# A change to a kernel

A Trainium2 kernel in raw Bass. Each change is traced through the code before it is run; then its result is given, and at the end why.

## The inputs

The reference program's inputs, by name, type and shape:

~~~text
x: float32 [12500, 128]
src: int32 [200000]
dst: int32 [200000]
edge_weight1: float32 [200000, 1]
L0_gnn_W1: float32 [256, 256]
L0_gnn_b1: float32 [256]
L0_gnn_W2: float32 [512, 128]
L0_gnn_b2: float32 [128]
L1_gnn_W_in: float32 [128, 128]
L1_gnn_b_in: float32 [128]
L1_gnn_Wq: float32 [2, 128, 128]
L1_gnn_bq: float32 [2, 128]
L1_gnn_Wk: float32 [2, 128, 128]
L1_gnn_bk: float32 [2, 128]
L1_gnn_Wv: float32 [2, 128, 128]
L1_gnn_bv: float32 [2, 128]
L1_gnn_We: float32 [2, 1, 128]
L1_gnn_Wskip: float32 [2, 128, 128]
L1_gnn_bskip: float32 [2, 128]
L1_gnn_Wbeta: float32 [2, 384, 1]
L1_gnn_bn_gamma: float32 [2, 128]
L1_gnn_bn_beta: float32 [2, 128]
~~~

## The kernel

This version passes the check below. Parts that the changes do not touch are left out, as marked.

~~~python
from contextlib import ExitStack, contextmanager
import concourse.bass as bass
from concourse import mybir
ALU = mybir.AluOpType
ACT = mybir.ActivationFunctionType
# ... lines 6 to 11 stand in the diff
D = 128
HID = 256
HEADS = 4
C = D // HEADS
# ... lines 16 to 18 left out
NB = -(-N // P)
NP = NB * P
CH = 32
GR = 4
KG = CH // GR
STEPS = -(-(-(-E // P) + NB - 1) // (P)) * P
STEPS = STEPS if STEPS % (2 * CH) == 0 else STEPS + CH
NC_ = STEPS // CH
PAIRS = NC_ // 2
# ... lines 28 to 33 stand in the diff
QW = D + HEADS
AW = HEADS * (C + 2)
MW = D + 1
RING = 2 * CH
# ... lines 38 to 41 left out
GROUPS = TILES // GR
RG = RING // GR
SB = RG * GR
LAPS, REST = divmod(GROUPS, 2 * RG)
EARLY = 8
SUM_BANKS = 4
# ... lines 48 to 50 left out
class Chain:
    def __init__(self, eng, sem):
        self.eng, self.sem, self.base, self.n = eng, sem, 0, 0
    def link(self, ins):
        self.n += 1
        ins.then_inc(self.sem, 1)
        self.eng.wait_ge(self.sem, self.base + self.n)
    def mark(self, ins):
        self.n += 1
        ins.then_inc(self.sem, 1)
        return self.n
    def need(self, mark):
        self.eng.wait_ge(self.sem, self.base + mark)
# ... lines 64 to 72 left out
def room(nc, phase):
    with ExitStack() as ctx:
        def sb(name, shape, dt=F32):
            return ctx.enter_context(nc.sbuf_tensor(f"{phase}_{name}", shape, dt))
        def psum(name, shape):
            return ctx.enter_context(nc.psum_tensor(f"{phase}_{name}", shape, F32))
        sems = []
        def sem(name):
            sems.append(nc.alloc_semaphore(f"{phase}_{name}"))
            return sems[-1]
        yield sb, psum, sem
# ... lines 84 to 87 left out
def bc(ap, dim, shape):
    return ap.unsqueeze(dim).to_broadcast(shape)
def declare(nc, t, ctx):
    def dram(name, shape, dt=F32):
# ... lines 92 to 97 stand in the diff
    t.slot_d = dram("ring_place_of_step", [STEPS], I32)
    t.bank_d = dram("bank_of_step", [STEPS], I32)
    t.end_d = dram("last_step_group_of_block", [NB], I32)
    t.need_d = dram("tile_group_of_step", [STEPS], I32)
    t.last_d = dram("step_group_of_last_use", [STEPS], I32)
    t.step_d = dram("step_records", [STEPS, HK])
# ... lines 104 to 112 left out
    t.kv_d = dram("key_value", [NP, 2 * D])
# ... lines 114 to 122 left out
def declare_sums(nc, t, ctx):
    t.acc = ctx.enter_context(nc.sbuf_tensor("sums", [P, NB * AW], F32))
def setup_phase(nc, t, x, edge_rows, last_dst):
    with room(nc, "setup") as (sb, psum, sem):
# ... lines 127 to 146 left out
        endi = sb("endi", [P, 1], I32)
        endg = sb("endg", [P, 1], I32)
        tval = sb("tval", [SJ, P])
        tcap = sb("tcap", [SJ, P])
        tci = sb("tci", [SJ, P], I32)
        bi = sb("bi", [SJ, P], I32)
# ... lines 153 to 158 stand in the diff
        df = sb("df", [P, SJ, P])
        sf = sb("sf", [P, SJ, P])
        rel = sb("rel", [P, SJ, P])
# ... lines 162 to 169 left out
        both = sb("both", [P, SJ])
# ... lines 171 to 174 left out
        psR = psum("ps_rows", [P, 512])
# ... lines 176 to 179 left out
        rows_in = [sem(f"rows_in{n}") for n in range(len(HALVES))]
        dst_ready, pen_step, rel_ready, pen_ready, srec_ready, turned, copied, tables_out, chain_v = (
# ... lines 182 to 184 left out
        with nc.Block() as block:
            @block.sync
            def _(sp):
                with nc.allow_non_contiguous_dma("small tables"):
                    sp.dma_start(lastd[:, :], last_dst.partition_broadcast(P)).then_inc(last_in, 16)
                    sp.dma_start(lastr[:, :], last_dst.rearrange(by_row, p=P)).then_inc(last_in, 16)
                    norm.sync(sp)
                    sp.wait_ge(rows_ready, 1)
# ... lines 193 to 198 stand in the diff
                    places = t.place_d.rearrange("(j a) (b e) -> (a b) j e", a=P // CH, e=P)
                    for n, (lo, hi) in enumerate(HALVES):
                        sp.wait_ge(rel_ready, n + 1)
                        sp.dma_start(places[:, lo:hi, :], rel[:, lo:hi, :]).then_inc(tables_out, 16)
                        sp.wait_ge(pen_ready, n + 1)
                        sp.dma_start(t.pen_d.rearrange("(j p) w -> p j w", p=P)[:, lo:hi, :], pen[:, lo:hi, :]).then_inc(tables_out, 16)
                        sp.wait_ge(copied, hi)
                        sp.dma_start(t.edge_d[:, :, P * lo:P * hi], erec[:, :, P * lo:P * hi]).then_inc(tables_out, 16)
                        sp.dma_start(t.src_d[:, P * lo:P * hi], srec_i[:, P * lo:P * hi]).then_inc(tables_out, 16)
# ... lines 208 to 214 stand in the diff
                pool.iota(part[:, :], [[0, 1]], 0, 1, allow_small_or_imprecise_dtypes=True).then_inc(iotas, 1)
                pool.iota(hv[:, :], [[1, HEADS * CH]], 0, -CH, allow_small_or_imprecise_dtypes=True).then_inc(iotas, 1)
                pool.iota(sval[:, :], [[P, SJ]], 0, 1, allow_small_or_imprecise_dtypes=True).then_inc(iotas, 1)
                pool.iota(svalm[:, :], [[P, SJ]], -1, 1, allow_small_or_imprecise_dtypes=True).then_inc(iotas, 1)
                pool.iota(first[:, :], [[P, SJ]], 1 - NB, 0, allow_small_or_imprecise_dtypes=True).then_inc(iotas, 1)
# ... lines 220 to 224 left out
                for n, (lo, hi) in enumerate(HALVES):
                    for j in range(lo, hi):
                        pool.indirect_dma_start(rec[:, j, :], None, edge_rows,
                                                bass.IndirectOffsetOnAxis(ap=ti[:, j:j + 1], axis=0)).then_inc(rows_in[n], 16)
                for n, (lo, hi) in enumerate(HALVES):
                    part_of = [P, hi - lo, P]
                    pool.wait_ge(dst_ready, n + 1)
                    pool.tensor_tensor(pen[:, lo:hi, 1:P], df[:, lo:hi, 1:P], df[:, lo:hi, 0:P - 1], ALU.subtract).then_inc(pen_step, 1)
                    pool.tensor_tensor(pen[:, lo:hi, P + 1:2 * P + 1], df[:, lo:hi, :],
                                       df[:, lo:hi, 0:1].to_broadcast(part_of), ALU.subtract).then_inc(pen_step, 1)
                    pool.tensor_tensor(pen[:, lo:hi, 2 * P + 1:3 * P + 1], df[:, lo:hi, :],
                                       df[:, lo:hi, P - 1:P].to_broadcast(part_of), ALU.subtract).then_inc(pen_step, 1)
            @block.vector
            def _(dve):
# ... lines 239 to 252 left out
                def count(out, j, lo, hi, against, op):
# ... lines 254 to 261 left out
                dve.sem_inc(cols_ready, 1)
# ... lines 263 to 269 left out
                link(dve.tensor_copy(lastuse[:, :], finf[:, :]))
                link(dve.tensor_scalar(lastuse[:, :], lastuse[:, :], GR.bit_length() - 1, None, ALU.arith_shift_right))
                dve.wait_ge(rows_turned, 1)
# ... lines 273 to 278 stand in the diff
                dve.sem_inc(rows_ready, 1)
                link(dve.tensor_scalar(below[:, :], bfull[:, :], part[:, 0:1], 0.0, ALU.is_le, ALU.add, accum_out=upto[:, :]))
                link(dve.tensor_tensor(ended[:, :], upto[:, :], part[:, :], ALU.add))
# ... lines 282 to 284 left out
                def records(n):
# ... lines 286 to 290 left out
                    dve.sem_inc(dst_ready, 1)
# ... lines 292 to 297 left out
                    dve.sem_inc(rel_ready, 1)
# ... lines 299 to 331 left out
            def _(pe):
                pe.wait_ge(cols_ready, 1)
                pe.transpose(psR[0:SJ, 0:P], tf[:, :], t.ident[:, :])
                pe.transpose(psR[0:SJ, P:2 * P], bf[:, :], t.ident[:, :]).then_inc(rows_turned, 1)
# ... lines 336 to 344 left out
            def _(act):
# ... lines 346 to 351 left out
                act.sem_inc(norm.h_ready, 2)
# ... lines 353 to 376 left out
    last = NG // 2 - 1
# ... lines 378 to 384 left out
class Norm:
# ... lines 386 to 392 left out
    def moments(self, dve, chain, x, h):
# ... lines 394 to 396 left out
        dve.sem_inc(self.go_aggr, 1)
# ... lines 398 to 401 left out
    def coefficients(self, dve, chain, n, h):
# ... lines 403 to 405 left out
        dve.sem_inc(self.ln_ready, 1)
# ... lines 407 to 459 left out
class OwnHidden:
    def __init__(self, t, w1, b1, sb, psum, sem):
# ... lines 462 to 494 left out
    def load(self, act, turn):
        n, h, g = turn
        act.dma_start(self.hb[:, h, :, :], block_rows(self.t.h_d)[:, bass.ds(n * 2, 2), :]).then_inc(self.h_in[h], 16)
# ... lines 498 to 524 left out
class OwnOutput:
    def __init__(self, t, w2, b2, sb, psum, sem):
# ... lines 527 to 540 left out
    def tensor(self, pe, turn):
# ... lines 542 to 545 left out
        if not (isinstance(n, int) and n >= SPANS):
# ... lines 547 to 549 left out
            for j in range(2):
                at = self.ps[:, D * j:D * j + D]
# ... lines 552 to 555 left out
    def load(self, act, turn):
        n, h, g = turn
        act.dma_start(self.gb[:, h, :, :], self.t.g_d.rearrange("c p n -> p c n")[:, :, bass.ds(n * SPAN, SPAN)]).then_inc(self.g_in[h], 16)
    def scalar(self, act, turn):
# ... lines 560 to 563 left out
        if not (isinstance(n, int) and n >= SPANS):
# ... lines 565 to 571 left out
            act.dma_start(block_rows(self.t.r_d)[:, bass.ds(n * 2, 2), :], self.out[:, h, :, :]).then_inc(self.stored[h], 16)
# ... lines 573 to 575 left out
def sage_edges(nc, t, table, src_cols, tag, own, weight, bias):
    with room(nc, tag) as (sb, psum, sem):
        own = own(t, weight, bias, sb, psum, sem)
        msg = sb("msg", [P, RING * MW])
        sel = sb("sel", [P, RING, P])
        src = sb("src", [P, 2, SB], I32)
        rel = sb("rel", [P, STEPS])
        slot = sb("slot", [1, STEPS], I32)
        bank = sb("bank", [1, STEPS], I32)
        need = sb("need", [1, STEPS // EARLY], I32)
# ... lines 586 to 589 left out
        ones_set, rel_in, slot_in, need_in, ends_in, last_in, go_p = (
            sem(k) for k in ("ones_set", "rel_in", "slot_in", "need_in", "ends_in", "last_in", "go_p"))
        src_in = [sem(f"src_in{b}") for b in range(2)]
        gathered = [sem(f"gathered{k}") for k in range(RG)]
        place_free, tiles_in, away_ready, sel_built, sel_ready, sums_ready, bank_free, chain_v = (
            sem(k) for k in ("place_free", "tiles_in", "away_ready", "sel_built", "sel_ready", "sums_ready", "bank_free", "chain_v"))
        with nc.Block() as block:
            @block.sync
            def _(sp):
                def load_src(b, n):
                    sp.dma_start(src[:, b, :], src_cols[:, bass.ds(n * SB, SB)]).then_inc(src_in[b], 16)
# ... lines 601 to 603 left out
                def half_lap(half, first):
                    for k in range(RG):
                        landed(k, half)
                        if k >= BEHIND or not first:
                            last = sp.value_load(lastuse[0:1, bass.ds(half * RG + (k - BEHIND), 1)],
                                                 min_val=0, max_val=STEPS // GR - 1)
# ... lines 610 to 658 left out
            def _(act):
                def release(c, k):
                    top = act.value_load(newest[0:1, bass.ds(c * KG + k, 1)], min_val=0, max_val=NB - 1)
                    if k % (EARLY // GR) == 0:
                        tiles = act.value_load(need[0:1, bass.ds(c * (CH // EARLY) + k * GR // EARLY, 1)],
                                               min_val=0, max_val=GROUPS - 1)
# ... lines 665 to 678 left out
                def chunk(n, h, used):
                    for k in range(KG):
                        release(n, k)
                        build(n + 1, 1 - h, k, used)
# ... lines 683 to 721 left out
            def _(pe):
# ... lines 723 to 729 left out
                def chunk_sums(g, h):
                    c2 = g * 4 + 2 * h
                    for k in range(KG):
                        q = k // (KG // 2)
                        if k % (KG // 2) == 0:
                            at = loaded(places, slot, (c2 + q) * (CH // 2), RING - 1)
                            to = loaded(banks, bank, (c2 + q) * (CH // 2), SUM_BANKS - 1)
# ... lines 737 to 754 left out
def sage_dense(nc, t, w1, w2):
    with room(nc, "sage_dense") as (sb, psum, sem):
# ... lines 757 to 761 left out
        both = sb("both", [P, 2, GN])
# ... lines 763 to 773 left out
        with nc.Block() as block:
            @block.sync
            def _(sp):
                def load(n):
                    if n >= 2:
                        sp.wait_ge(both_ready, 2 * n - 2)
                    sp.dma_start(own[:, n % 2, :, :], nodes(t.u_d, n)).then_inc(own_in[n % 2], 16)
# ... lines 781 to 888 left out
    for lo, name in ((0, "q"), (QW, "k"), (QW + D, "v")):
# ... lines 890 to 899 left out
def output_project(nc, t, a):
    with room(nc, "output") as (sb, psum, sem):
# ... lines 902 to 918 left out
        half = sb("half", [P, 2, GB])
# ... lines 920 to 923 left out
        kv = sb("kv", [P, 2, GB, 2 * D])
# ... lines 925 to 941 left out
        with nc.Block() as block:
            @block.sync
            def _(sp):
                def load(n):
                    if n >= 3:
                        sp.wait_ge(z_ready, n - 2)
                        sp.wait_ge(exp_done, n - 2)
                    sp.dma_start(y[:, n % 3, :, :], block_rows(t.r_d)[:, n * GB:(n + 1) * GB, :]).then_inc(r_in[n % 3], 16)
# ... lines 950 to 956 left out
                for i in range(NG + 2):
# ... lines 958 to 966 left out
                    if 0 <= i - 2 < NG:
                        n = i - 2
                        sp.wait_ge(qkv_ready, 4 * n + 4)
                        sp.dma_start(block_rows(t.kv_d)[:, n * GB:(n + 1) * GB, :], kv[:, n % 2, :, :]).then_inc(kv_out[n % 2], 16)
# ... lines 971 to 976 left out
            def _(pool):
                chain = Chain(pool, chain_p)
                link = chain.link
                def mean(n):
                    pool.tensor_tensor(z_of(n), z_of(n), bc(per_block(t.inv, n), 2, [P, GB, D]), ALU.mult).then_inc(mean_ready, 1)
# ... lines 982 to 1004 left out
            def _(dve):
# ... lines 1006 to 1028 left out
                def take(n, part):
                    lo, hi = QUADS[part]
                    ps = psP[:, 2 * (part % 2):2 * (part % 2) + hi - lo, :]
                    rows = t.qreg[:, n * GB * QW:(n + 1) * GB * QW].rearrange("p (j w) -> p j w", w=QW)[:, lo:hi, :]
# ... lines 1033 to 1096 left out
            def _(act):
                def exponentials(n, lo, hi):
# ... lines 1099 to 1101 left out
                    for j in range(lo, hi):
                        at = n * GB + j
# ... lines 1104 to 1107 left out
                def apply(n):
# ... lines 1109 to 1111 left out
                    for j in range(GB):
                        at = n * GB + j
# ... lines 1114 to 1138 left out
                    if 0 <= i - 1 < NG:
                        enter(i - 1)
                act.wait_ge(exp_done, NG)
# ... lines 1142 to 1155 stand in the diff
        kv = sb("kv", [P, RING, 2 * D])
        sel = sb("sel", [P, SELG, GR, P])
        selT = sb("selT", [P, SELG, GR * P])
        place = sb("place", [P, 2, 2 * GR * P])
# ... lines 1160 to 1166 stand in the diff
        qwe = sb("qwe", [P, HEADS, CH])
        fwd = sb("fwd", [HR, P])
        run = sb("run", [HR, P])
        top = sb("top", [HR, P])
        below = sb("below", [HR, P])
        expo = sb("expo", [HR, P])
# ... lines 1173 to 1176 left out
        picked = sb("picked", [HR, 2, CH])
        side = sb("side", [HR, 2])
        newtop = sb("newtop", [HEADS, 1])
        drop = sb("drop", [HEADS, 1])
        fac = sb("fac", [HEADS, 1])
        facm = sb("facm", [HEADS, HEADS])
# ... lines 1183 to 1201 stand in the diff
            sem(k) for k in ("rows_ready", "ends_ready", "ends_summed", "sides_ready", "sides_spread", "drop_ready",
# ... lines 1203 to 1211 stand in the diff
            return kv[:, h * CH + k * GR:h * CH + k * GR + GR, :]
        with nc.Block() as block:
# ... lines 1214 to 1220 stand in the diff
                                 .partition_broadcast(P)).then_inc(place_in[q % 2], 16)
                for g in range(PAIRS):
                    for h in range(2):
                        c = g * 2 + h
                        sp.wait_ge(scored, c + 1)
                        sp.dma_start(src[:, h, :], t.src_d[:, bass.ds(c * CH, CH)]).then_inc(src_in[h], 16)
                        sp.wait_ge(wd_used, c + 1)
# ... lines 1228 to 1235 stand in the diff
                        places(c, h, g, 2)
                        sp.wait_ge(rel_used, c + 1)
                        sp.dma_start(rel[:, h, :], t.edge_d[:, 0, bass.ds(c * CH, CH)]).then_inc(rel_in[h], 16)
# ... lines 1239 to 1263 stand in the diff
                def multiply(a, k):
                    c, h, g = a
                    keys = slots(h, k)[:, :, 0:D].rearrange("p (b s) d -> p b s d", s=2)
                    dve.wait_ge(q_ready, KG * c + k + 1 + SELG)
                    dve.wait_ge(gathered[h * KG + k], 16 * GR * g + 16 * GR)
                    return mark(dve.tensor_tensor(keys, query(k)[:, :, :, 0:D], keys, ALU.mult))
# ... lines 1270 to 1274 left out
                def edge_term(a, k):
                    c, h, g = a
                    if k == 0:
                        dve.wait_ge(wd_in[h], 96 * g + 96)
                    w = wd[:, h, 0, k * GR:k * GR + GR].rearrange("p (b s) -> p b s", s=2)
                    dve.tensor_tensor(qwe[:, :, k * GR:k * GR + GR].rearrange("p h (b s) -> p b s h", s=2),
                                      query(k)[:, :, :, D:QW], bc(w, 3, [P, 2, 2, HEADS]), ALU.mult).then_inc(q_used, 1)
                def scores(a, k):
                    m = multiply(a, k)
                    edge_term(a, k)
                    need(m)
                    score_sum(a, k)
                def weigh(b, k):
                    c, h, g = b
# ... lines 1289 to 1305 stand in the diff
                    return mark(dve.tensor_tensor(values, values, bc(rescale[:, :], 2, [P, HEADS, C]), ALU.mult))
                def softmax(b, fill):
# ... lines 1308 to 1314 stand in the diff
                    dve.tensor_tensor(near, near, bc(wd[:, h, 1, :], 1, [P, HEADS, CH]), ALU.add).then_inc(scored, 1)
                    fill(0)
                    dve.wait_ge(rows_ready, c + 1)
                    m = mark(dve.tensor_tensor_scan(fwd[:, :], pen[:, h, 0:P], rows, -BIG, ALU.add, ALU.max))
                    need(m)
                    m = mark(dve.tensor_tensor_scan(run[:, ::-1], pen[:, h, P:0:-1], fwd[:, ::-1], -BIG, ALU.add, ALU.max))
# ... lines 1321 to 1333 left out
                    dve.tensor_tensor(sides[:, 1, :], fromright[:, 1:CH + 1], step[2], ALU.add).then_inc(sides_ready, 1)
                    need(m1)
                    m = mark(dve.tensor_tensor(newtop[:, :], fromright[:, 0:1], sides[:, 0, 0:1], ALU.max))
                    need(m)
                    m = mark(dve.tensor_tensor(drop[:, :], fromleft[:, 0:1], newtop[:, :], ALU.subtract))
# ... lines 1339 to 1345 stand in the diff
                    need(m)
                    m = mark(dve.tensor_reduce(side[:, :], picked[:, :, :], AX_X, ALU.add))
                    need(m)
                    m = mark(dve.scalar_tensor_tensor(top[:, :], pen[:, h, P + 1:2 * P + 1], side[:, 0:1], run[:, :],
# ... lines 1350 to 1354 left out
                    dve.tensor_tensor(below[:, :], rows, top[:, :], ALU.subtract).then_inc(below_ready, 1)
# ... lines 1356 to 1363 left out
                    dve.tensor_copy(mine[:, :, DEN:DEN + HEADS], p)
                    dve.tensor_tensor(mine[:, :, DEN + HEADS:D], p, bc(wd[:, h, 0, :], 2, [P, CH, HEADS]), ALU.mult)
                    m = mark(dve.tensor_scalar(rescale[:, :], psFac, 1.0, None, ALU.add))
                    need(m)
                    dve.sem_inc(wd_used, 1)
# ... lines 1369 to 1409 stand in the diff
                for g in range(PAIRS - 1):
                    stages(chunk(g + 1, 0), chunk(g, 1))
                    stages(chunk(g + 1, 1), chunk(g + 1, 0))
                stages(None, chunk(PAIRS - 1, 1))
# ... lines 1414 to 1430 stand in the diff
                    pe.wait_ge(q_used, KG * c + k + 1)
                    for i in range(GR):
                        last = pe.matmul(psQ[:, 2 * (k % 2) + i // 2, (i % 2) * QW:(i % 2) * QW + QW],
# ... lines 1434 to 1451 stand in the diff
                    pe.wait_ge(scored, c + 1 + 2)
                    pe.sem_inc(go_t, 1)
                    pe.transpose(rows, score[:, h, :, :].rearrange("p h t -> p (h t)"), t.ident[:, :]).then_inc(rows_ready, 1)
                    if a is not None:
                        queries(a, 1, at)
                    pe.wait_ge(ends_ready, c + 1)
                    pe.sem_inc(go_t, 1)
                    pe.matmul(psEnds[:, 0:CH], ends[:, 0, :], t.tsel[:, :], start=True, stop=True)
                    pe.matmul(psEnds[:, CH:2 * CH], ends[:, 1, :], t.tsel[:, :], start=True, stop=True).then_inc(ends_summed, 1)
                    pe.wait_ge(sides_ready, c + 1)
                    pe.sem_inc(go_t, 1)
                    pe.matmul(psSides, t.hselT[:, :], sides[:, :, :].rearrange("p s t -> p (s t)"),
# ... lines 1464 to 1481 stand in the diff
                for k in range(KG):
                    if k == KG // 2:
                        at = blocks_of(chunk(0, 0), 1)
                    queries(chunk(0, 0), k, at)
                queries(chunk(0, 1), 0, blocks_of(chunk(0, 1), 0))
# ... lines 1487 to 1494 left out
            def _(act):
                act.sem_inc(place_used, 2)
                act.sem_inc(rel_used, 2)
                def select(b, k):
# ... lines 1499 to 1505 stand in the diff
                                       scale=-1.0).then_inc(away_ready, 1)
# ... lines 1507 to 1513 stand in the diff
                    q = k // 2
                    if k % 2 == 0:
                        act.wait_ge(place_in[q % 2], 32 * c + (16 * (q // 2) + 16))
                    act.wait_ge(q_ready, KG * c + k + 1)
                    act.activation(selT[:, k % SELG, :], place[:, q % 2, (k % 2) * GR * P:(k % 2 + 1) * GR * P], ACT.Abs,
                                   bias=t.minus[:, 0:1]).then_inc(awayT_ready, 1)
                    act.wait_ge(awayT_ready, KG * c + k + 1)
                    if k % 2 == 1:
                        act.sem_inc(place_used, 1)
                    act.activation(selT[:, k % SELG, :], selT[:, k % SELG, :], ACT.Relu, bias=1.0,
                                   scale=-1.0).then_inc(selT_ready, 1)
                def stages(a, b, following):
# ... lines 1526 to 1531 left out
                    if a is not None:
                        select_turned(a, 5)
                    select(b, 3)
                    act.wait_ge(drop_ready, c + 1)
                    act.activation(fac[:, :], drop[:, :], ACT.Exp).then_inc(fac_exp, 1)
# ... lines 1537 to 1546 stand in the diff
                    select_turned(chunk(0, 0), k)
                for k in range(SELG):
                    select_turned(chunk(0, 1), k)
                stages(chunk(0, 1), chunk(0, 0), chunk(1, 0))
                with act.Fori(0, PAIRS - 2) as g:
# ... lines 1552 to 1556 left out
def conv_after(nc, t, layer, a, out):
    final = layer == LAYERS - 1
    with room(nc, f"after{layer}") as (sb, psum, sem):
# ... lines 1560 to 1573 left out
        kv = work[:, :, :].rearrange("p (b k) n -> p b (k n)", b=2).rearrange("p b (j d) -> p b j d", j=GB)
        wide = sb("wide", [P, GB, HEADS, C])
# ... lines 1576 to 1611 left out
        with nc.Block() as block:
            @block.sync
            def _(sp):
                def load(n):
                    sp.dma_start(hT[:, columns(n)], t.hT_d[:, columns(n)]).then_inc(h_in[n], 16)
# ... lines 1617 to 1636 left out
                else:
                    for i in range(NG + 1):
# ... lines 1639 to 1641 left out
                        if i >= 1:
                            n = i - 1
                            sp.wait_ge(qkv_ready, 4 * n + 4)
                            sp.dma_start(rows_of(t.kv_d, n), kv[:, n % 2, :, :]).then_inc(stored[n % 2], 16)
# ... lines 1646 to 1649 left out
            def _(dve):
                chain = Chain(dve, chain_v)
                link = chain.link
                def front(n):
# ... lines 1654 to 1660 left out
                    dve.tensor_tensor(made[:, n % 2, :, :, :], g[:, :, 2 * HEADS:AW].rearrange("p j (h c) -> p j h c", h=HEADS),
                                      bc(r, 3, full4), ALU.mult).then_inc(front_ready, 1)
                def gated(n):
                    dve.wait_ge(gate_ready, n + 1)
                    dve.tensor_tensor(xrT[:, n % 3, :], xrT[:, n % 3, :], outT[:, n % 3, :], ALU.subtract).then_inc(dif_done, 1)
# ... lines 1666 to 1678 left out
                dve.tensor_copy(wall[:, :, :], bc(wcols[:, :], 2, [P, 2, P])).then_inc(w_ready, 1)
# ... lines 1680 to 1696 left out
                dve.tensor_tensor(shift[:, :], beta[:, :], shift[:, :], ALU.subtract).then_inc(shift_ready, 1)
# ... lines 1698 to 1700 left out
                def take(n, part):
                    lo, hi = QUADS[part]
                    banks = psP[:, 2 * (part % 2):2 * (part % 2) + hi - lo, :]
                    rows = t.qreg[:, n * GB * QW:(n + 1) * GB * QW].rearrange("p (j w) -> p j w", w=QW)[:, lo:hi, :]
# ... lines 1705 to 1730 left out
            def _(pool):
                chain = Chain(pool, chain_p)
                def weigh(n):
                    pool.wait_ge(front_ready, 2 * n + 2)
                    if n >= 1:
                        pool.wait_ge(out_ready, n)
                    chain.link(pool.tensor_tensor(wide[:, :, :, :], bc(edge[:, n % 2, :, :], 3, full4),
                                                  bc(web[:, :].rearrange("p (h c) -> p h c", h=HEADS), 1, full4), ALU.mult))
                    pool.tensor_tensor(made[:, n % 2, :, :, :], made[:, n % 2, :, :, :], wide[:, :, :, :],
                                       ALU.add).then_inc(out_ready, 1)
# ... lines 1741 to 1757 left out
            def _(pe):
# ... lines 1759 to 1792 left out
                def turn_back(n):
# ... lines 1794 to 1796 left out
                    for j in range(GB):
                        at = 1024 * (n % 2) + P * j
# ... lines 1799 to 1854 left out
def lay_out(inputs):
# ... lines 1856 to 1859 left out
    src = np.zeros((STEPS * P,), a["src"].dtype)
# ... lines 1861 to 1865 left out
    rows = dst.reshape(STEPS, P)
# ... lines 1867 to 1904 left out
~~~

## The check

Each version is built for the chip and then run in the instruction-level simulator with its race detector on. The run must end, and the outputs must be finite and agree with the reference within bounds. A version can fail by a data race, a semaphore race, a deadlock, NaN or inf, wrong values, a read of memory that it has not written, or a refusal by the build. The simulator fills memory that was never written with NaN and refuses most reads of bytes that still belong to an earlier tile.

## Change 1, to the kernel above

~~~diff
--- before.py
+++ after.py
@@ -6,6 +6,7 @@
 AX_X = mybir.AxisListType.X
 F32 = mybir.dt.float32
 I32 = mybir.dt.int32
+BF16 = mybir.dt.bfloat16
 P = 128
 N = 12500
 E = 200000
@@ -28,6 +29,8 @@
 SJ = STEPS // P
 HALVES = ((0, SJ // 2), (SJ // 2, SJ))
 RW = 3 * P + 2
+WB = GR // 2
+WLEN = 2 * CH + KG
 GB = 7
 NG = NB // GB
 GN = GB * P
@@ -92,6 +95,7 @@
         return nc.dram_tensor(name, shape, dt, kind="Internal").ap()
     def sb(name, shape, dt=F32):
         return ctx.enter_context(nc.sbuf_tensor(name, shape, dt))
+    t.w_d = dram("window_records", [NC_, WLEN], I32)
     t.b_d = dram("block_of_step", [NC_, CH], I32)
     t.edge_d = dram("edge_records", [P, RK, STEPS])
     t.src_d = dram("source_records", [P, STEPS], I32)
@@ -153,6 +157,11 @@
         slot = sb("slot", [SJ, P], I32)
         need = sb("need", [SJ, P], I32)
         bank = sb("bank", [SJ, P], I32)
+        basef = sb("basef", [SJ, P // GR])
+        basei = sb("basei", [SJ, P // GR], I32)
+        local = sb("local", [SJ, P])
+        upper = sb("upper", [SJ, P])
+        where = sb("where", [SJ, P], I32)
         finf = sb("finf", [SJ, P])
         lastuse = sb("lastuse", [SJ, P], I32)
         rec = sb("rec", [P, SJ, RW], I32)
@@ -193,6 +202,10 @@
                     for table, rows_i in ((t.slot_d, slot), (t.need_d, need), (t.last_d, lastuse), (t.bank_d, bank),
                                           (t.b_d.rearrange("c b -> (c b)"), bi)):
                         sp.dma_start(table.rearrange(by_row, p=P), rows_i[:, :]).then_inc(tables_out, 16)
+                    chunks = t.w_d.rearrange("(j q) w -> j q w", q=P // CH)
+                    for lo, rows_i in ((0, where), (CH, basei), (CH + KG, bi)):
+                        wide = rows_i[:, :].rearrange("j (q t) -> j q t", q=P // CH)
+                        sp.dma_start(chunks[:, :, lo:lo + wide.shape[2]], wide).then_inc(tables_out, 16)
                     sp.wait_ge(ends_ready, 1)
                     sp.dma_start(t.end_d.rearrange("(p a) -> p a", a=1), endg[0:NB, :],
                                  allow_slow_non_contiguous=True).then_inc(tables_out, 16)
@@ -208,7 +221,7 @@
                     sp.wait_ge(srec_ready, 1)
                     sp.dma_start(t.step_d.rearrange("(j p) w -> p j w", p=P), srec[:, :, :],
                                  allow_slow_non_contiguous=True).then_inc(tables_out, 16)
-                    sp.wait_ge(tables_out, 16 * (7 + 4 * len(HALVES)))
+                    sp.wait_ge(tables_out, 16 * (10 + 4 * len(HALVES)))
             @block.gpsimd
             def _(pool):
                 pool.iota(t.iota[:, :], [[1, P]], 0, 0, allow_small_or_imprecise_dtypes=True).then_inc(iotas, 1)
@@ -273,6 +286,13 @@
                 link(dve.tensor_scalar(tcap[:, :], psR[0:SJ, 0:P], TILES - 1.0, None, ALU.min))
                 link(dve.tensor_copy(tci[:, :], tcap[:, :]))
                 link(dve.tensor_copy(bi[:, :], psR[0:SJ, P:2 * P]))
+                of_window = psR[0:SJ, P:2 * P].rearrange("j (g e) -> j g e", e=GR)
+                link(dve.tensor_scalar(basef[:, :], of_window[:, :, 0], float(NB - GR), None, ALU.min))
+                link(dve.tensor_copy(basei[:, :], basef[:, :]))
+                link(dve.tensor_tensor(local[:, :].rearrange("j (g e) -> j g e", e=GR), of_window,
+                                       bc(basef[:, :], 2, [SJ, P // GR, GR]), ALU.subtract))
+                link(dve.tensor_scalar(upper[:, :], local[:, :], float(WB), 512.0 - WB * AW, ALU.is_ge, ALU.mult))
+                link(dve.scalar_tensor_tensor(where[:, :], local[:, :], float(AW), upper[:, :], ALU.mult, ALU.add))
                 link(dve.tensor_scalar(need[:, :], tci[:, :], GR.bit_length() - 1, None, ALU.arith_shift_right))
                 link(dve.tensor_scalar(bank[:, :], bi[:, :], SUM_BANKS - 1, None, ALU.bitwise_and))
                 link(dve.tensor_scalar(slot[:, :], tci[:, :], RING - 1, None, ALU.bitwise_and))
@@ -1142,14 +1162,20 @@
                 act.activation(lse[:, :], tot[:, :], ACT.Ln).then_inc(lse_ready, 1)
 def chunk(g, half):
     return g * 2 + half, half, g
-PAIR = 2
-KP = CH // PAIR
-BANKS = 3
 SELG = 4
 NEAR = 3
 DEN = D - 2 * HEADS
-ADDS = (0, 7, 14, 20, 26, CH)
-PAIRS_OF = ((0, 4), (4, 7), (7, 10), (10, 13), (13, KP))
+LASTK = -(-(-(-E // P) + NB - 1 - (NC_ - 1) * CH) // GR)
+BLKS = 3
+assert NEAR < LASTK <= KG
+def groups(a):
+    c = a[0]
+    return LASTK if isinstance(c, int) and c == NC_ - 1 else KG
+def slots_of(a, b):
+    ks = range(NEAR, groups(a)) if a is not None else [None]
+    count, n = groups(b), len(ks)
+    at = [-(-count * i // n) for i in range(n + 1)]
+    return list(zip(ks, at, at[1:]))
 def conv_edges(nc, t, tag):
     with room(nc, tag) as (sb, psum, sem):
         HR = HEADS * CH
@@ -1160,7 +1186,8 @@
         src = sb("src", [P, 2, CH], I32)
         rel = sb("rel", [P, 2, CH])
         wd = sb("wd", [P, 2, 2, CH])
-        blk = sb("blk", [1, 2, CH], I32)
+        blk = sb("blk", [1, BLKS, WLEN], I32)
+        zero = sb("zero", [P, WB * AW], BF16)
         pen = sb("pen", [HR, 2, PW])
         stp = sb("stp", [HEADS, 2, CH, HK])
         score = sb("score", [P, 2, HEADS, CH])
@@ -1183,19 +1210,20 @@
         node = sb("node", [HEADS, P])
         rescale = sb("rescale", [P, HEADS])
         psQ = psum("ps_query", [P, 4, 512])
-        psC = psum("ps_sums", [P, BANKS, 512])
-        psM = psum("ps_small", [P, 512])
-        rows = psM[0:HR, 0:P]
-        psEnds = psM[0:HEADS, P:P + 2 * CH]
-        psSides = psM[0:HR, 192:192 + 2 * CH]
-        psFac = psM[:, 256:256 + HEADS]
-        psExp = psM[:, 264:264 + HR]
-        rel_in, wd_in, blk_in, src_in, place_in = (
-            [sem(f"{k}{h}") for h in range(2)] for k in ("rel_in", "wd_in", "blk_in", "src_in", "place_in"))
+        psC = psum("ps_sums", [P, 4 * 512])
+        small = WB * AW
+        rows = psC[0:HR, small:small + P]
+        psExp = psC[:, 512 + small:512 + small + HR]
+        psEnds = psC[0:HEADS, 1024 + small:1024 + small + 2 * CH]
+        psSides = psC[0:HR, 1024 + small + 2 * CH:1024 + small + 4 * CH]
+        psFac = psC[:, 1536 + small:1536 + small + HEADS]
+        rel_in, wd_in, src_in, place_in = (
+            [sem(f"{k}{h}") for h in range(2)] for k in ("rel_in", "wd_in", "src_in", "place_in"))
+        blk_in = [sem(f"blk_in{b}") for b in range(BLKS)]
         gathered = [sem(f"gathered{k}") for k in range(2 * KG)]
         go_v, go_p, go_t, chain_v = (sem(k) for k in ("go_v", "go_p", "go_t", "chain_v"))
-        scored, wd_used, rel_used, blk_used, away_ready = (
-            sem(k) for k in ("scored", "wd_used", "rel_used", "blk_used", "away_ready"))
+        scored, wd_used, rel_used, bases_read, places_read, zero_set, away_ready = (
+            sem(k) for k in ("scored", "wd_used", "rel_used", "bases_read", "places_read", "zero_set", "away_ready"))
         sel_ready, selT_ready, awayT_ready, place_used, q_ready, q_used = (
             sem(k) for k in ("sel_ready", "selT_ready", "awayT_ready", "place_used", "q_ready", "q_used"))
         rows_ready, ends_ready, ends_summed, sides_ready, sides_spread, drop_ready, fac_exp, fac_ready = (
@@ -1203,9 +1231,8 @@
                              "fac_exp", "fac_ready"))
         below_ready, expo_ready, expo_turned, pv_ready, sums_ready, ps_used = (
             sem(k) for k in ("below_ready", "expo_ready", "expo_turned", "pv_ready", "sums_ready", "ps_used"))
-        def sums_of(h, step):
-            w = (step % PAIR) * AW
-            return psC[:, (KP * h + step // PAIR) % BANKS, w:w + AW]
+        def window(n):
+            return psC[:, 1024 * (n % 2):1024 * (n % 2) + 1024].rearrange("p (b w) -> p b w", b=2)[:, :, 0:WB * AW]
         def query(k):
             return psQ[:, 2 * (k % 2):2 * (k % 2) + 2, 0:2 * QW].rearrange("p b (s w) -> p b s w", s=2)
         def slots(h, k):
@@ -1214,7 +1241,6 @@
             @block.sync
             def _(sp):
                 flat = t.place_d.rearrange("c n -> (c n)")
-                steps = t.b_d.rearrange("c n -> (c n)")
                 def places(c, h, g, q):
                     sp.wait_ge(place_used, 4 * c + q + 1)
                     sp.dma_start(place[:, q % 2, :], flat[bass.ds(c * (CH * P) + q * (2 * GR * P), 2 * GR * P)]
@@ -1228,8 +1254,10 @@
                         sp.dma_start(wd[:, h, :, :], t.edge_d[:, 1:3, bass.ds(c * CH, CH)]).then_inc(wd_in[h], 16)
                         places(c, h, g, 0)
                         places(c, h, g, 1)
-                        sp.wait_ge(blk_used, c + 1)
-                        sp.dma_start(blk[:, h, :], steps[bass.ds(c * CH, CH)].rearrange("(a n) -> a n", a=1)).then_inc(blk_in[h], 16)
+                        if c >= BLKS:
+                            sp.wait_ge(bases_read, c - BLKS + 1)
+                            sp.wait_ge(places_read, c - BLKS + 1)
+                        sp.dma_start(blk[:, c % BLKS, :], t.w_d[c:c + 1, :]).then_inc(blk_in[c % BLKS], 16)
                         for k in range(HEADS):
                             sp.dma_start(pen[CH * k:CH * k + CH, h, :], t.pen_d[bass.ds(c * CH, CH), :]).then_inc(wd_in[h], 16)
                         sp.dma_start(stp[:, h, :, :], t.step_d[bass.ds(c * CH, CH), :].partition_broadcast(HEADS)).then_inc(wd_in[h], 16)
@@ -1239,25 +1267,30 @@
                         places(c, h, g, 3)
             @block.gpsimd
             def _(pool):
-                with pool.Fori(0, PAIRS) as g:
+                def gathers(a):
+                    c, h, g = a
+                    pool.wait_ge(src_in[h], 16 * g + 16)
+                    for k in range(groups(a)):
+                        pool.wait_ge(sums_ready, KG * c + k + 1)
+                        pool.sem_inc(go_p, 1)
+                        for i in range(GR):
+                            j = k * GR + i
+                            pool.indirect_dma_start(
+                                kv[:, h * CH + j, :], None, t.kv_d,
+                                bass.IndirectOffsetOnAxis(ap=src[:, h, j:j + 1], axis=0)).then_inc(gathered[h * KG + k], 16)
+                with pool.Fori(0, PAIRS - 1) as g:
                     for h in range(2):
-                        c = g * 2 + h
-                        pool.wait_ge(src_in[h], 16 * g + 16)
-                        for k in range(KG):
-                            pool.wait_ge(sums_ready, KP * c + 2 * k + 2)
-                            pool.sem_inc(go_p, 1)
-                            for i in range(GR):
-                                j = k * GR + i
-                                pool.indirect_dma_start(
-                                    kv[:, h * CH + j, :], None, t.kv_d,
-                                    bass.IndirectOffsetOnAxis(ap=src[:, h, j:j + 1], axis=0)).then_inc(gathered[h * KG + k], 16)
+                        gathers(chunk(g, h))
+                for h in range(2):
+                    gathers(chunk(PAIRS - 1, h))
             @block.vector
             def _(dve):
                 chain = Chain(dve, chain_v)
                 link, mark, need = chain.link, chain.mark, chain.need
-                regs = [dve.alloc_register(f"{tag}_sumblock{i}") for i in range(CH // 2)]
-                for s, n in ((scored, 2), (wd_used, 2), (blk_used, 2), (q_used, 2), (ps_used, 2)):
+                regs = [dve.alloc_register(f"{tag}_sumblock{i}") for i in range(KG + 1)]
+                for s, n in ((scored, 2), (wd_used, 2), (q_used, 2)):
                     dve.sem_inc(s, n)
+                dve.memset(zero[:, :], 0.0).then_inc(zero_set, 1)
                 link(dve.memset(fromleft[:, :], -BIG))
                 link(dve.memset(fromright[:, :], -BIG))
                 link(dve.memset(t.acc[:, :], 0.0))
@@ -1289,17 +1322,18 @@
                     values = slots(h, k)[:, :, D:2 * D].rearrange("p i (h c) -> p i h c", h=HEADS)
                     dve.tensor_tensor(values, values, bc(slots(h, k)[:, :, DEN:DEN + HEADS], 3, [P, GR, HEADS, C]),
                                       ALU.mult).then_inc(pv_ready, 1)
-                def blocks_of(b, half):
+                def bases_of(b):
                     c, h, g = b
-                    if half == 0:
-                        dve.wait_ge(blk_in[h], 16 * g + 16)
-                        dve.sem_inc(go_v, 1)
-                    dve.load(regs, blk[0:1, h, half * (CH // 2):(half + 1) * (CH // 2)])
-                    if half == 1:
-                        dve.sem_inc(blk_used, 1)
-                    return [dve.snap(r, min_val=0, max_val=NB - 1) for r in regs]
+                    dve.wait_ge(blk_in[c % BLKS], 16 * (c // BLKS) + 16)
+                    dve.sem_inc(go_v, 1)
+                    dve.load(regs, blk[0:1, c % BLKS, CH:CH + KG + 1])
+                    dve.sem_inc(bases_read, 1)
+                    return [dve.snap(r, min_val=0, max_val=NB - 1 if i == KG else NB - GR) for i, r in enumerate(regs)]
                 def rescaled(b, at):
-                    a = t.acc[:, bass.ds(at[0] * AW, AW)]
+                    c, h, g = b
+                    if c > 0:
+                        dve.wait_ge(ps_used, KG * c)
+                    a = t.acc[:, bass.ds(at[KG] * AW, AW)]
                     tops = a[:, 0:2 * HEADS].rearrange("p (k h) -> p k h", h=HEADS)
                     values = a[:, 2 * HEADS:AW].rearrange("p (h c) -> p h c", h=HEADS)
                     dve.tensor_tensor(tops, tops, bc(rescale[:, :], 1, [P, 2, HEADS]), ALU.mult)
@@ -1308,7 +1342,7 @@
                     c, h, g = b
                     step = [stp[:, h, :, n] for n in range(HK)]
                     near = score[:, h, :, :]
-                    dve.wait_ge(q_used, KG * c + KG + 2)
+                    dve.wait_ge(q_used, KG * c + groups(b) + 2)
                     need(chain.n)
                     m = mark(dve.tensor_tensor(near, near, qwe[:, :, :], ALU.add))
                     need(m)
@@ -1339,7 +1373,7 @@
                     need(m)
                     dve.tensor_scalar(drop[:, :], drop[:, :], 0.0, None, ALU.min).then_inc(drop_ready, 1)
                     dve.tensor_copy(fromleft[:, 0:1], fromleft[:, CH:CH + 1])
-                    at = blocks_of(b, 0)
+                    at = bases_of(b)
                     dve.wait_ge(sides_spread, c + 1)
                     m = mark(dve.tensor_tensor(picked[:, :, :], psSides.rearrange("p (s t) -> p s t", s=2),
                                                bc(t.tsel[:, :], 1, [HR, 2, CH]), ALU.mult))
@@ -1369,41 +1403,34 @@
                     return at
                 def stages(a, b):
                     c, h, g = b
-                    before = [None]
-                    def add(step, at):
-                        j = step // PAIR
-                        if step % PAIR == 0:
-                            dve.wait_ge(sums_ready, KP * c + (j + 1 + 2 * KP))
-                        if step > 0 and step % PAIR == 0:
-                            dve.wait_ge(ps_used, KP * c + (j + 2))
-                        else:
-                            need(before[0])
-                        acc = t.acc[:, bass.ds(at[step % (CH // 2)] * AW, AW)]
-                        ins = dve.tensor_tensor(acc, acc, sums_of(h, step), ALU.add)
-                        if step % PAIR < PAIR - 1:
-                            before[0] = mark(ins)
-                        else:
-                            ins.then_inc(ps_used, 1)
+                    def add(k):
+                        n = KG * c + k
+                        dve.wait_ge(sums_ready, n + 1 + 2 * KG)
+                        if n > 0:
+                            dve.wait_ge(ps_used, n)
+                        acc = t.acc[:, bass.ds(at[k] * AW, GR * AW)].rearrange("p (b w) -> p b w", b=2)
+                        dve.tensor_tensor(acc, acc, window(n), ALU.add).then_inc(ps_used, 1)
                     def fill(k):
                         if a is not None:
                             scores(a, k)
                     at = softmax(b, fill)
                     weigh(b, 0)
-                    before[0] = rescaled(b, at)
-                    for k in range(1, KG):
+                    scaled = rescaled(b, at)
+                    lead = groups(b) if a is not None else 3
+                    for k in range(1, lead):
                         weigh(b, k)
-                    for k in range(NEAR, KG):
+                    need(scaled)
+                    for k, lo, hi in slots_of(a, b):
                         if a is not None:
                             m = multiply(a, k)
                             edge_term(a, k)
-                        lo, hi = ADDS[k - NEAR], ADDS[k - NEAR + 1]
-                        for step in range(lo, hi):
-                            if step == CH // 2:
-                                at = blocks_of(b, 1)
-                            add(step, at)
-                            if step == lo and a is not None:
+                        for n in range(lo, hi):
+                            add(n)
+                            if n == lo and a is not None:
                                 need(m)
                                 score_sum(a, k)
+                            if lead + n < groups(b):
+                                weigh(b, lead + n)
                 for k in range(KG):
                     scores(chunk(0, 0), k)
                 stages(chunk(0, 1), chunk(0, 0))
@@ -1414,17 +1441,26 @@
             @block.tensor
             def _(pe):
                 pe.sem_inc(q_ready, SELG)
-                pe.sem_inc(sums_ready, 2 * KP)
+                pe.sem_inc(sums_ready, 2 * KG)
+                pe.wait_ge(zero_set, 1)
                 regs = [pe.alloc_register(f"{tag}_queryblock{i}") for i in range(CH // 2)]
+                wregs = [pe.alloc_register(f"{tag}_windowplace{i}") for i in range(CH // 2)]
                 def loaded():
                     return [pe.snap(r, min_val=0, max_val=NB - 1) for r in regs]
                 def blocks_of(a, half):
                     c, h, g = a
                     if half == 0:
-                        pe.wait_ge(blk_in[h], 16 * g + 16)
+                        pe.wait_ge(blk_in[c % BLKS], 16 * (c // BLKS) + 16)
                         pe.sem_inc(go_t, 1)
-                    pe.load(regs, blk[0:1, h, half * (CH // 2):(half + 1) * (CH // 2)])
+                    lo = CH + KG + half * (CH // 2)
+                    pe.load(regs, blk[0:1, c % BLKS, lo:lo + CH // 2])
                     return loaded()
+                def window_places(b, half):
+                    c, h, g = b
+                    pe.load(wregs, blk[0:1, c % BLKS, half * (CH // 2):(half + 1) * (CH // 2)])
+                    if half == 1:
+                        pe.sem_inc(places_read, 1)
+                    return [pe.snap(r, min_val=0, max_val=512 + (WB - 1) * AW) for r in wregs]
                 def queries(a, k, at):
                     c, h, g = a
                     pe.wait_ge(selT_ready, KG * c + k + 1)
@@ -1434,18 +1470,24 @@
                                          selT[:, k % SELG, P * i:P * i + P],
                                          t.qreg[:, bass.ds(at[(k * GR + i) % (CH // 2)] * QW, QW)], start=True, stop=True)
                     last.then_inc(q_ready, 1)
-                def sums(b, lo, hi):
+                def sums(b, lo, hi, to):
                     c, h, g = b
-                    for j in range(lo, hi):
-                        k = j // (GR // PAIR)
-                        if j % (GR // PAIR) == 0:
-                            pe.wait_ge(pv_ready, KG * c + k + 1)
-                            pe.wait_ge(sel_ready, KG * c + k + 1)
-                        pe.wait_ge(ps_used, KP * c + j + (1 if h == 0 and j < 2 else 0))
-                        for step in range(PAIR * j, PAIR * j + PAIR):
-                            last = pe.matmul(sums_of(h, step), sel[:, k % SELG, step % GR, :],
-                                             kv[:, h * CH + step, DEN:2 * D], start=True, stop=True)
+                    for k in range(lo, hi):
+                        n = KG * c + k
+                        if k == KG // 2:
+                            to = window_places(b, 1)
+                        if n >= 2:
+                            pe.wait_ge(ps_used, n - 1)
+                        pe.wait_ge(pv_ready, n + 1)
+                        for half in range(2):
+                            pe.matmul(window(n)[:, half, :], zero[:, 0:P], zero[:, :], start=True, stop=True)
+                        pe.wait_ge(sel_ready, n + 1)
+                        for i in range(GR):
+                            j = k * GR + i
+                            last = pe.matmul(psC[:, bass.ds(to[j % (CH // 2)] + 1024 * (n % 2), AW)], sel[:, k % SELG, i, :],
+                                             kv[:, h * CH + j, DEN:2 * D], start=False, stop=False, skip_group_check=True)
                         last.then_inc(sums_ready, 1)
+                    return to
                 def stages(a, b, following):
                     c, h, g = b
                     at = loaded()
@@ -1464,18 +1506,19 @@
                               start=True, stop=True).then_inc(sides_spread, 1)
                     if a is not None:
                         queries(a, 2, at)
+                    to = window_places(b, 0)
                     pe.wait_ge(expo_ready, c + 1)
                     pe.sem_inc(go_t, 1)
                     pe.transpose(psExp, expo[:, :], t.ident[0:HR, 0:HR])
                     pe.wait_ge(fac_ready, c + 1)
                     pe.sem_inc(go_t, 1)
                     pe.matmul(psFac, node[:, :], facm[:, :], start=True, stop=True).then_inc(expo_turned, 1)
-                    for k in range(NEAR, KG):
+                    for k, lo, hi in slots_of(a, b):
                         if a is not None:
                             if k == KG // 2:
                                 at = blocks_of(a, 1)
                             queries(a, k, at)
-                        sums(b, *PAIRS_OF[k - NEAR])
+                        to = sums(b, lo, hi, to)
                     if following is not None:
                         queries(following, 0, blocks_of(following, 0))
                 at = blocks_of(chunk(0, 0), 0)
@@ -1499,7 +1542,7 @@
                     c, h, g = b
                     if k == 0:
                         act.wait_ge(rel_in[h], 16 * g + 16)
-                    act.wait_ge(sums_ready, KP * c + 2 * k + 2 + 2 * KP - 2 * SELG)
+                    act.wait_ge(sums_ready, KG * c + k + 1 + 2 * KG - SELG)
                     for i in range(GR):
                         j = k * GR + i
                         act.activation(sel[:, k % SELG, i, :], t.iota[:, :], ACT.Abs, bias=rel[:, h, j:j + 1],
@@ -1507,7 +1550,7 @@
                     act.wait_ge(away_ready, CH * c + GR * k + GR)
                     act.activation(sel[:, k % SELG, :, :], sel[:, k % SELG, :, :], ACT.Relu, bias=1.0,
                                    scale=-1.0).then_inc(sel_ready, 1)
-                    if k == KG - 1:
+                    if k == groups(b) - 1:
                         act.sem_inc(rel_used, 1)
                 def select_turned(a, k):
                     c, h, g = a
@@ -1537,10 +1580,11 @@
                     act.wait_ge(below_ready, c + 1)
                     act.activation(expo[:, :], below[:, :], ACT.Exp).then_inc(expo_ready, 1)
                     if a is not None:
-                        select_turned(a, 6)
-                        select_turned(a, 7)
+                        for k in range(6, groups(a)):
+                            select_turned(a, k)
                     for k in range(SELG):
-                        select(b, SELG + k)
+                        if SELG + k < groups(b):
+                            select(b, SELG + k)
                         if following is not None:
                             select_turned(following, k)
                 for k in range(KG):
~~~

### Trace

1. Hunks in order.
- `BF16`, `WB = 2`, `WLEN = 2*32 + 8 = 72`; DRAM table `w_d [NC_, WLEN]`.
- Setup: tiles `basef`, `basei`, `local`, `upper`, `where`; three more DMAs on `tables_out`; final count 7 to 10; five VectorE ops reading `psR`.
- `LASTK`, `BLKS = 3`, `groups`, `slots_of` replace `PAIR`, `ADDS`, `PAIRS_OF`.
- `blk` becomes `[1, 3, 72]`; bf16 tile `zero`; `psC` becomes `[P, 2048]` and takes over `rows`, `psExp`, `psEnds`, `psSides`, `psFac` from `psM`.
- Semaphores: three `blk_in`, `bases_read`, `places_read`, `zero_set`; `blk_used` goes; `window(n)` replaces `sums_of`.
- SP loads `blk[:, c % 3]`; Pool peels the last pair and counts `sums_ready` per group.
- VectorE: `bases_of`, `rescaled` waits on `ps_used`, `add(k)` adds a whole window; the `ps_used` pre-increment goes.
- TensorE: `window_places`, zeroing matmuls, sums with `start=False` at register offsets.
- ScalarE: new `sums_ready` count, loops cut to `groups`.

2. Numbers. E/P rounds up to 1563, NB = 98, the sum 1660 gives STEPS = 1664, NC_ = 52, PAIRS = 26, SJ = 13, KG = 8, AW = 136, QW = 132. LASTK = ceil((1660 - 1632)/4) = 7, so the assert holds. `slots_of` with both chunks full gives (3,0,2), (4,2,4), (5,4,5), (6,5,7), (7,7,8). With a = chunk 51 it gives (3,0,2), (4,2,4), (5,4,6), (6,6,8). With a = None it gives (None,0,7).

3. Window table. `where = local*136 + 240*(local >= 2)` gives 0, 136, 512, 648, and 648 equals `max_val`. The step count E/P + NB - 1 fits a block index that rises by at most one per step, so `local` stays within 0..3; the clamp at 94 keeps blocks 94..97 inside `acc`. The columns of `w_d` are 0:32 `where`, 32:40 `basei`, 40:72 `bi`. `bases_of` reads 32:41, so `at[8]` is the first step's block, the value `at[0]` held before. Each new op takes one PSUM input and is linked before `rows_ready`. The DMA count 5 + 3 + 1 + 1 = 10 matches.

4. PSUM map. `psQ` holds 4 banks and `psC` 4, a total of 8. Within `psC`, window 0 covers columns 0:272 of banks 0 and 1, window 1 those of banks 2 and 3. `small = 272`: `rows` sits in bank 0 at 272:400, `psExp` in bank 1 at 272:400, `psEnds` and `psSides` in bank 2 at 272:400, `psFac` in bank 3 at 272:276. The bytes are disjoint but the banks are shared. The Trainium skill, "PSUM — Partial Sum Buffer", states that two engines on one bank and quadrant collide even at different columns, so each pairing needs an order by bank.

5. Bank 0, start of stage c: can the transpose into `rows` meet an add of chunk c-1? TensorE runs `pe.wait_ge(scored, c + 1 + 2)` first. `scored` fires on the second VectorE instruction after `need(chain.n)`, queued behind all adds of c-1. The adds carry `ps_used`, not the chain. Add n waits `ps_used >= n`, so add 6 (window 0, banks 0 and 1) has completed before add 7 issues, and `scored` comes later still. Bank 0 is free by then.

6. Banks 2 and 3: add 7 of chunk c-1 reads them. `psEnds` is written after `ends_ready`, `psFac` after `fac_ready`. No `ps_used >= 8c` wait precedes these; `rescaled` holds that wait but runs later. Both signals descend from VectorE instructions that completed far behind add 7 in the same queue: `scored`, then `rows_ready`, then marked scans with `need`. VectorE's queue is strict FIFO and its pipeline drains per op, so add 7's reads are over. The old code had separate banks here, which makes this order new, and it rests on the waits for `ends_ready` and `fac_ready`, raised by VectorE instructions queued behind add 7, rather than on a `ps_used` wait.

7. End of softmax: can the zeroing matmuls meet VectorE reads of `psExp` and `psFac`? Window 8c (banks 0, 1) waits `pv_ready >= 8c + 1`, which `weigh(b, 0)` raises. That call follows softmax, which ends in `m = mark(dve.tensor_scalar(rescale, psFac, ...))` and `need(m)`. The wait was placed before the zeroing matmuls, so `psFac`, and the `psExp` and `rows` reads queued ahead of it, are finished. The read of `psSides` into `picked` has its own `need(m)`. The lines that define `p` are left out. ScalarE's printed lines touch no `psC` bank.

8. Windows against adds. TensorE group n waits `ps_used >= n - 1`, meaning adds 0..n-2 are complete, and add n-2 was the last reader of that window. Add n waits `sums_ready >= n + 17`: 16 pre-increments plus n+1 groups. For n = 0 that is 17, for n = 100 it is 117, for n = 414 it is 431. While add n reads one bank pair, group n+1 writes the other. Overlapping `acc` windows are ordered by `ps_used >= n`, and `need(scaled)` orders the rescale before add 0.

9. Written bits. Each zeroing matmul clears its bank's bits, writes 0 into columns 0:272 and sets the bits there on all 128 partitions. The sums then accumulate at 0, 136, 512 or 648, each 136 wide and inside one bank. The outputs in the small region all use `start=True` or a transpose and precede the zeroing. `zero` is bf16 for both operands with 272 columns, the output is fp32, and `zero_set` orders the memset. Summing zeros loses no precision.

10. `blk` ring. The load for c waits for both readers of c-3. `bases_read` and `places_read` each rise once per chunk; `blocks_of(a, 1)` for that chunk ran one stage before `window_places(b, 1)`, and the read of its half 0 earlier still. These increments follow register loads, as `blk_used` did. `window_places` has no `blk_in` wait, but `blocks_of(.., 0)` waited for that chunk earlier on TensorE. Chunk 3 needs `places_read >= 1` from stage 0 and is first needed at the end of stage 1, so no cycle forms. `c % BLKS` needs an integer c: the SP and VectorE loops are Python ranges, and the TensorE outer loop is left out. `wregs` are reloaded at k = 4 after the first-half values are spent.

11. Short last chunk. Chunk 51 runs 7 groups. VectorE scores 0..2 and 3..6, and waits `q_used >= 408 + 7 + 2 = 417`, which is 2 + 415. TensorE issues queries 0..6, ScalarE `select_turned` up to 6 and `select` up to 6, Pool 7 gathers. Since only the final chunk is short, the `KG * c` bases stay valid. Steps 28..31 of `score`, `qwe` and `kv` keep finite values from earlier chunks, and those steps are padding that is never summed. ScalarE's `Fori(0, PAIRS - 2)` ends short of chunk 51; the tail lines are left out. With a = None, `lead = 3` weighs 0..2, then add n releases weigh 3+n up to 6, ahead of TensorE's need.

12. Remaining counts. ScalarE `select(b, k)` waits `8c + k + 13`, that is 8c + k - 3 groups done, so the user of slot k % 4 four groups back is complete. Pool waits `8c + k + 1`, which is group k of chunk c-2. In the slot order TensorE needs `q_used` for k-2 and `ps_used` for n-2, both issued by VectorE before the add that waits on that group, for example slot 4: groups 2 and 3 need adds 0 and 1 from slot 3.

13. Weighing. No certain fault follows from the printed lines: counts, indices and written bits agree. The riskiest new accesses are the TensorE writes into banks shared with the softmax outputs. `pe.wait_ge(pv_ready, n + 1)` ahead of the zeroing matmuls closes them at the end of softmax, and step 6 leans on VectorE queue order, so a bank conflict is the likeliest failure if one appears. The forecast is a pass.

Verdict before the run: it passes the check (chance of passing: 66 in 100).

### Result

The version passed the check. It also gave the right result on a Trainium2 chip.

## Why change 1 passed

A near version failed with a data race:

~~~text
PsumBankConflict: PSUM bank conflict (core 0): DVE READ(conv0_ps_sums) and the earlier PE WRITE(conv0_ps_sums) both use PSUM bank 5, partitions 0-31, and nothing orders them: the earlier instruction is PE instruction #4502 and engine DVE is only synchronized with PE instructions through #4496.
Prior Instruction I-36827 :  PE Matmult out=[dt.float32@conv0_ps_sums_set+512:[[2048, 128], [1, 272]]] in=[dt.bfloat16@conv0_zero_set:[[272, 128], [1, 272]], dt.bfloat16@conv0_zero_set:[[272, 128], [1, 128]]] start_tensor_calc=True stop_tensor_calc=True tile_size=(128, 128) tile_position=(0, 0) 
[cut]
~~~

From that version to this one:

~~~diff
--- before.py
+++ after.py
@@ -1479,7 +1479,7 @@
                         if n >= 2:
                             pe.wait_ge(ps_used, n - 1)
+                        pe.wait_ge(pv_ready, n + 1)
                         for half in range(2):
                             pe.matmul(window(n)[:, half, :], zero[:, 0:P], zero[:, :], start=True, stop=True)
-                        pe.wait_ge(pv_ready, n + 1)
                         pe.wait_ge(sel_ready, n + 1)
                         for i in range(GR):
~~~

The riskiest place is the first zeroing of each chunk. `window(n)` for even n covers `psC` columns 0:272 and 512:784, and `psExp` sits at 784:912, in the same bank as the second half. For n = 8c the wait on `ps_used` covers only earlier adds, and at n = 0 it is skipped.

The line that holds it is `pe.wait_ge(pv_ready, n + 1)` ahead of the zeroing matmuls. `weigh(b, 0)` raises `pv_ready` after softmax's `need(m)` on the `psFac` read, so the softmax reads of PSUM are behind it.

The near version has that wait after the zeroing. Its message names I-36827, a matmul of `conv0_zero_set` into `conv0_ps_sums_set+512`, 272 columns: the second zeroing matmul of an even window. The VectorE read in bank 5 is not named; it is likely the `psExp` read, since VectorE waits for the instructions that fill `psExp` and `psFac`, not for the zeroing that follows them.

The rule comes from the message and agrees with the Trainium skill, "PSUM — Partial Sum Buffer": two engines on one bank and quadrant need an order even at disjoint columns. In the original kernel `psExp` lay in `psM`, a bank that held the small outputs and none of the sums in `psC`. The near version on a chip: not run.

The trace in hindsight. Step 7 decided it: it named the `pv_ready` wait ahead of the zeroing matmuls, the line the near version lacks there.

False: step 1, "five VectorE ops reading `psR`", and step 3, "Each new op takes one PSUM input". Only two of the five, those writing `basef` and `local`, read `psR`; those writing `basei`, `upper` and `where` read SBUF alone. Loose: step 11, "Pool 7 gathers", counts groups; each group issues `GR` = 4 indirect DMAs, 28 in all.

Step 3 inferred the range 0..3 of `local` from the step count. Steps 6, 7, 10 and 11 rested on left-out lines: the producers of `ends_ready` and `fac_ready`, the definition of `p`, the TensorE outer loop, the ScalarE tail. The pass settles these for the checked inputs, and the detector accepted step 6's order.

To carry over. When small PSUM outputs are moved into spare columns of banks that matmuls also write, check each TensorE write to such a bank, zeroing matmuls included, for a wait that follows the last read of that bank by another engine. Disjoint columns give no protection.
